# A change to a kernel

A Trainium2 kernel in Tile for eight cores. Each change is traced through the code before it is run; then its result is given, and at the end why.

## The inputs

From the reference program:

~~~python
kernel_name = 'mk_adaln_d1_jaxref_r4_ee35c0'
~~~

The reference program's inputs, by name, type and shape, before any split over the cores:

~~~text
L0_attn_x: bfloat16 [2, 2048, 256]
L0_attn_Wq: bfloat16 [256, 1024]
L0_attn_Wk: bfloat16 [256, 1024]
L0_attn_Wv: bfloat16 [256, 1024]
L0_attn_Wo: bfloat16 [1024, 256]
L0_ffn_g1: bfloat16 [256]
L0_ffn_g2: bfloat16 [256]
L0_ffn_Wq: bfloat16 [256, 256]
L0_ffn_Wkc: bfloat16 [64, 256]
L0_ffn_Wvc: bfloat16 [64, 256]
L0_ffn_Wo: bfloat16 [256, 256]
L0_ffn_Wr: bfloat16 [8, 256]
L0_ffn_expert_bias: bfloat16 [8]
L0_ffn_sW1: bfloat16 [256, 256]
L0_ffn_sW2: bfloat16 [256, 256]
L0_ffn_sW3: bfloat16 [256, 256]
L0_ffn_eW1: bfloat16 [8, 256, 256]
L0_ffn_eW2: bfloat16 [8, 256, 256]
L0_ffn_eW3: bfloat16 [8, 256, 256]
L0_c: bfloat16 [2, 256]
L0_wmod: bfloat16 [256, 1536]
~~~

## The kernel

This version passes the check below.

~~~python
from contextlib import ExitStack
import numpy as np
import ml_dtypes
import concourse.bass as bass
import concourse.tile as tile
from concourse import mybir
from concourse.libnrt import PhysicalAddress, get_dma_mask_from_physical, logical_to_physical_core_id
from concourse.kernels.custom_comms.mesh import tile_mesh_allgather_device
DT = mybir.dt
F32, BF, F16 = DT.float32, DT.bfloat16, DT.float16
AF = mybir.ActivationFunctionType
ALU = mybir.AluOpType
AX = mybir.AxisListType
GROUPS = [list(range(8))]
SAME = all(
    logical_to_physical_core_id(lg, n, trn_type="TRN2") == logical_to_physical_core_id(lg, n + 2, trn_type="TRN2")
    for lg in range(128)
    for n in range(2)
)
ALL = ("core_a", "core_b", "hbm")
def input_shard_spec():
    return {
        "L0_c": ("core_a", None),
        "L0_ffn_eW1": (ALL, None, None),
        "L0_ffn_eW2": (ALL, None, None),
        "L0_ffn_eW3": (ALL, None, None),
    }
def _tables():
    key = np.arange(128)[:, None]
    qry = np.arange(64)[None, :]
    band = np.where((key >= qry) & (key <= qry + 64), 0.0, -1e30).astype(np.float32)
    bt = np.concatenate([band.T, band.T], 0)
    masks = np.tile(bt[None, :, None, :], (8, 1, 8, 1))
    for r in (0, 4):
        masks[r, :, 0, :64] = -1e30
    return masks.reshape(8 * 128, 1024).astype(ml_dtypes.bfloat16)
def kernel(tc, ins, outs):
    nc = tc.nc
    out = outs[0]
    PS = bass.MemoryType.PSUM
    pid = nc.partition_id()
    masks_d = nc.inline_tensor(_tables(), name="band_masks")
    id_d = nc.inline_tensor(np.eye(128, dtype=np.float32), name="ident_f32")
    idb_d = nc.inline_tensor(np.eye(128).astype(ml_dtypes.bfloat16), name="ident_bf")
    sel_np = np.zeros((8, 8, 128), np.float32)
    for e in range(8):
        sel_np[e, e, :] = 1.0
    sel_d = nc.inline_tensor(sel_np.reshape(8, 1024).astype(ml_dtypes.bfloat16), name="sel_rows")
    with ExitStack() as ctx:
        per = ctx.enter_context(tc.tile_pool(name="per", bufs=1))
        T = lambda name, shape, d: per.tile(shape, d, name=name)
        xf = ins["L0_attn_x"].rearrange("b s d -> (b s) d")
        x_u = T("x_u", [128, 5, 256], BF)
        nc.sync.dma_start(
            out=x_u[:, 1:4, :],
            in_=xf[bass.ds(pid * 512 + 64, 384), :].rearrange("(j p) d -> p j d", p=128),
        )
        nc.sync.dma_start(out=x_u[0:64, 4, :], in_=xf[bass.ds(pid * 512 + 448, 64), :])
        nc.sync.dma_start(out=x_u[0:64, 0, :], in_=xf[bass.ds((pid * 512 + 4032) % 4096, 64), :])
        nc.sync.dma_start(out=x_u[64:128, 0, :], in_=xf[bass.ds(pid * 512, 64), :])
        cT = T("cT", [128, 2], BF)
        nc.scalar.dma_start(out=cT[:], in_=ins["L0_c"].rearrange("o (k p) -> p (o k)", p=128))
        wmod = T("wmod", [128, 2, 1536], BF)
        wm_v = ins["L0_wmod"].rearrange("(k p) n -> p k n", p=128)
        id32 = T("id32", [128, 128], F32)
        nc.scalar.dma_start(out=id32[:], in_=id_d[:, :])
        nc.scalar.dma_start(out=wmod[:, :, 0:512], in_=wm_v[:, :, 0:512])
        wqkv = [T("a" + n, [128, 2, 1024], BF) for n in ("Wq", "Wk", "Wv")]
        for q, n, eng in ((2, "Wv", nc.sync), (0, "Wq", nc.scalar), (1, "Wk", nc.sync)):
            eng.dma_start(out=wqkv[q][:], in_=ins["L0_attn_" + n].rearrange("(k p) n -> p k n", p=128))
        idb = T("idb", [128, 128], BF)
        nc.scalar.dma_start(out=idb[:], in_=idb_d[:, :])
        maskT = T("maskT", [128, 8, 128], BF)
        nc.sync.dma_start(
            out=maskT[:], in_=masks_d[bass.ds(pid * 128, 128), :].rearrange("p (b n) -> p b n", b=8)
        )
        eraw = T("eraw", [128, 3, 2, 256], BF)
        for m, n in enumerate(("eW1", "eW3", "eW2")):
            nc.sync.dma_start(
                out=eraw[:, m], in_=ins["L0_ffn_" + n].rearrange("e (k p) n -> p (e k) n", p=128)
            )
        sraw = T("sraw", [128, 5, 2, 256], BF)
        for m, n in enumerate(("sW1", "sW3", "sW2", "Wq", "Wo")):
            nc.sync.dma_start(
                out=sraw[:, m], in_=ins["L0_ffn_" + n].rearrange("(k p) n -> p k n", p=128)
            )
        aWo = T("aWo", [128, 8, 256], BF)
        nc.sync.dma_start(out=aWo[:], in_=ins["L0_attn_Wo"].rearrange("(k p) n -> p k n", p=128))
        x_t = T("x_t", [128, 4, 256], BF)
        nc.sync.dma_start(
            out=x_t[:], in_=xf[bass.ds(pid * 512, 512), :].rearrange("(j p) d -> p j d", p=128)
        )
        nc.sync.dma_start(out=wmod[:, :, 512:1536], in_=wm_v[:, :, 512:1536])
        kvraw = T("kvraw", [128, 256], BF)
        nc.sync.dma_start(out=kvraw[0:64, :], in_=ins["L0_ffn_Wkc"][:, :])
        nc.sync.dma_start(out=kvraw[64:128, :], in_=ins["L0_ffn_Wvc"][:, :])
        wr_raw = T("wr_raw", [8, 256], BF)
        nc.sync.dma_start(out=wr_raw[:], in_=ins["L0_ffn_Wr"][:, :])
        g12 = T("g12", [128, 2, 2], BF)
        nc.sync.dma_start(out=g12[:, 0, :], in_=ins["L0_ffn_g1"].rearrange("(k p) -> p k", p=128))
        nc.sync.dma_start(out=g12[:, 1, :], in_=ins["L0_ffn_g2"].rearrange("(k p) -> p k", p=128))
        ebias = T("ebias", [128, 8], BF)
        nc.sync.dma_start(
            out=ebias[:], in_=ins["L0_ffn_expert_bias"].rearrange("(o e) -> o e", o=1).to_broadcast([128, 8])
        )
        selr = T("selr", [8, 8, 128], BF)
        nc.sync.dma_start(out=selr[:], in_=sel_d.rearrange("p (e q) -> p e q", e=8))
        ewT = T("ewT", [128, 8, 1536], BF)
        swT = T("swT", [128, 5, 2, 256], BF)
        wkT = T("wkT", [128, 2, 128], BF)
        wvT = T("wvT", [128, 2, 64], BF)
        wrT = T("wrT", [128, 2, 8], BF)
        g32 = T("g32", [128, 2, 2], F32)
        modB = T("modB", [128, 4, 256], F32)
        modC = T("modC", [128, 4], F32)
        x1 = T("x1", [128, 4, 256], F32)
        X = T("X", [128, 4, 256], F32)
        oT_hi = T("oT_hi", [128, 8, 512], BF)
        oT_lo = T("oT_lo", [128, 8, 512], BF)
        shift2 = T("shift2", [128, 1], F32)
        nc.vector.memset(shift2[:], -48.0)
        nhalf = T("nhalf", [128, 8], F32)
        nc.vector.memset(nhalf[:], -0.5)
        npre = T("npre", [128, 8], F32)
        nc.gpsimd.tensor_tensor(npre[:, 0:1], nhalf[:, 0:1], nhalf[:, 0:1], ALU.mult)
        eye2 = T("eye2", [128, 64], BF)
        ones = T("ones", [128, 1], F32)
        nc.vector.memset(ones[:], 1.0)
        FIVE = [mybir.EngineType.PE, mybir.EngineType.Activation, mybir.EngineType.DVE, mybir.EngineType.Pool, mybir.EngineType.SP]
        def in_range(den, n, bank):
            ok = T(f"ok{n}", [128, n], F32)
            nc.vector.tensor_scalar(ok[:], den, 1e-25, None, ALU.is_ge)
            nc.vector.scalar_tensor_tensor(ok[:], den, 1e30, ok[:], ALU.is_le, ALU.mult)
            tot = T(f"tot{n}", [128, 1], F32)
            nc.vector.reduce_sum(tot[:], ok[:], axis=AX.X)
            pf = bank([1, 1], F32)
            nc.tensor.matmul(pf[:], tot[:], ones[:], start=True, stop=True)
            cnt = T(f"cnt{n}", [1, 1], DT.int32)
            nc.vector.tensor_scalar(cnt[:], pf[:], 128.0 * n - 0.5, None, ALU.is_le)
            return cnt
        def rsqrt(o, var, eps, w):
            n = var.shape[-1]
            l = w.tile([128, 8], F32, name="lnv")
            nc.vector.tensor_scalar_add(l[:, 0:n], var, eps)
            nc.gpsimd.tensor_tensor(o, l[:, 0:n], nhalf[:, 0:n], ALU.pow)
        kv_mine = T("kv_mine", [128, 1284], BF)
        kv_rest = T("kv_rest", [128, 3, 1284], BF)
        fence = T("fence", [128, 1], F32)
        nc.vector.memset(fence[:], 0.0)
        v16 = kv_mine[:, 1024:1284].bitcast(F16).rearrange("p (j d) -> p j d", d=65)
        def kv_exchange():
            with tc.collective(replica_groups=GROUPS, shared_outs=[kv_rest[:], fence[:]], sems=2) as cc:
                arrived, passed = cc.sems
                met = cc.remote_sem_update_broadcast(passed).ins
                for arm in tc.SwitchCoreId([mybir.EngineType.Pool], n=256 if SAME else 512):
                    rank = arm.logical % 8
                    mine = logical_to_physical_core_id(arm.logical, arm.node_id_4, trn_type="TRN2")
                    free = 0xFFFF
                    for d in (1, 2, 3):
                        mate = (rank // 4) * 4 + (rank + d) % 4
                        ph = logical_to_physical_core_id(arm.logical - rank + mate, arm.node_id_4, trn_type="TRN2")
                        ok = get_dma_mask_from_physical(mine, ph) & free
                        use = sum(1 << e for e in [e for e in range(16) if ok >> e & 1][:5])
                        assert bin(use).count("1") == 5
                        free &= ~use
                        pa = PhysicalAddress.from_phys(ph)
                        cc.remote_dma(
                            kv_rest[:, 3 - d, :], kv_mine[:], remote_sem=arrived, pid=pa.pnc, routing_id=pa.rid,
                            dma_engine_mask=use,
                        )
                cc.wait_inc(arrived, 15, acquire=[kv_rest[:]])
                cc.wait_inc(passed, met.remote_sem_inc(), acquire=[fence[:]])
        ENG = {mybir.EngineType.PE, mybir.EngineType.Activation, mybir.EngineType.DVE}
        with (
            tc.tile_pool(name="w1", bufs=2) as wk,
            tc.tile_pool(name="pA", bufs=1, space=PS) as pp,
        ):
            two = lambda t: pp.tile([128, 2, 512], F32, name=t)
            one = lambda t: pp.tile([128, 512], F32, name=t)
            with tc.tile_pool(name="a1", bufs=1) as a1, tc.manual_schedule(engines=ENG):
                warm = wk.tile([128, 1], F32, name="warm")
                nc.scalar.activation(warm[:], shift2[:], AF.Exp)
                st = wk.tile([128, 5, 6], F32, name="st")
                mv = wk.tile([128, 5, 2], F32, name="mv")
                nc.vector.memset(mv[:], 1.0)
                for j in (1, 2, 3, 4, 0):
                    n = 128 if j < 4 else 64
                    nc.vector.bn_stats(st[0:n, j, :], x_u[0:n, j, :])
                    nc.vector.bn_aggr(mv[0:n, j, :], st[0:n, j, :])
                rs = wk.tile([128, 5], F32, name="rs")
                rsqrt(rs[:], mv[:, :, 1], 1e-5, wk)
                c32 = wk.tile([128, 2], F32, name="c32")
                nc.vector.tensor_copy(c32[:], cT[:])
                s32 = wk.tile([128, 2], F32, name="s32")
                nc.scalar.activation(s32[:], c32[:], AF.Exp, scale=-1.0)
                nc.vector.tensor_scalar_add(s32[:], s32[:], 1.0)
                nc.vector.reciprocal(s32[:], s32[:])
                nc.vector.tensor_mul(s32[:], s32[:], c32[:])
                s3 = wk.tile([128, 2, 3], BF, name="s3")
                for i in range(3):
                    nc.vector.tensor_copy(s3[:, :, i], s32[:])
                    if i < 2:
                        nc.vector.tensor_sub(s32[:], s32[:], s3[:, :, i])
                sB = a1.tile([128, 2, 3, 128], BF, name="sB")
                nc.gpsimd.tensor_copy(sB[:], s3[:].unsqueeze(3).to_broadcast([128, 2, 3, 128]))
                pc = one("tr")
                for q in range(4):
                    for k in range(2):
                        nc.tensor.matmul(
                            pc[:, 4 * q : 4 * q + 3], wmod[:, k, q * 128 : q * 128 + 128], s3[:, k, :],
                            start=(k == 0), stop=(k == 1),
                        )
                xn = a1.tile([128, 5, 256], F32, name="xn")
                h32 = xn[:].rearrange("p a b -> p (a b)")[:, 0:1152].rearrange("p (k n) -> p k n", k=2)
                h_hi = a1.tile([128, 2, 576], BF, name="h_hi")
                h_lo = a1.tile([128, 2, 576], BF, name="h_lo")
                hp = [two("A"), two("B")]
                for j in range(5):
                    n = 128 if j < 4 else 64
                    nc.vector.tensor_scalar(
                        xn[0:n, j, :], x_u[0:n, j, :], mv[0:n, j, 0:1], rs[0:n, j : j + 1], ALU.subtract, ALU.mult
                    )
                    for k in range(2):
                        dst = hp[k][:, 0, j * 128 : j * 128 + 128] if j < 4 else hp[k][:, 1, 0:64]
                        nc.tensor.transpose(dst, xn[0:n, j, k * 128 : k * 128 + 128], id32[0:n, 0:n])
                pcv = pc[:, 0:16].rearrange("p (q t) -> p q t", t=4)[:, :, 0:3]
                nc.vector.reduce_sum(modC[:], pcv, axis=AX.X)
                nc.vector.tensor_scalar_add(modC[:, 2:4], modC[:, 2:4], 1.0)
                for k in range(2):
                    flat = hp[k][:].rearrange("p a b -> p (a b)")[:, 0:576]
                    nc.scalar.activation(
                        h32[:, k, :], flat, AF.Identity, scale=modC[:, 2 + k : 3 + k], bias=modC[:, k : k + 1]
                    )
                    nc.vector.tensor_copy(h_hi[:, k, :], h32[:, k, :])
                    nc.vector.tensor_sub(h_lo[:, k, :], h32[:, k, :], h_hi[:, k, :])
                nc.gpsimd.memset(v16[:, :, 64:65], 1.0)
                v_hi = a1.tile([128, 5, 16, 65], BF, name="v_hi")
                v_lo = a1.tile([128, 5, 16, 64], BF, name="v_lo")
                vo_hi = a1.tile([128, 4, 16, 65], BF, name="vo_hi")
                vo_lo = a1.tile([128, 4, 16, 64], BF, name="vo_lo")
                nc.gpsimd.memset(v_hi[:, :, :, 64:65], 1.0)
                for j in range(5):
                    n = 128 if j < 4 else 64
                    pv = two("CAB"[j % 3])
                    for half in range(2):
                        i = 0
                        for hh in (h_hi, h_lo):
                            for k in range(2):
                                nc.tensor.matmul(
                                    pv[0:n, half, :], hh[:, k, j * 128 : j * 128 + n],
                                    wqkv[2][:, k, half * 512 : half * 512 + 512], start=(i == 0), stop=(i == 3),
                                )
                                i += 1
                    src = pv[0:n].rearrange("p a (h d) -> p (a h) d", d=64)
                    nc.scalar.copy(v_hi[0:n, j, :, 0:64], src)
                    nc.vector.tensor_sub(v_lo[0:n, j], src, v_hi[0:n, j, :, 0:64])
                for j in range(4):
                    nc.sync.dma_start(out=vo_hi[0:64, j], in_=v_hi[64:128, j])
                    nc.sync.dma_start(out=vo_hi[64:128, j], in_=v_hi[0:64, j + 1])
                    nc.sync.dma_start(out=vo_lo[0:64, j], in_=v_lo[64:128, j])
                    nc.sync.dma_start(out=vo_lo[64:128, j], in_=v_lo[0:64, j + 1])
                nc.gpsimd.tensor_copy(g32[:], g12[:])
                ew_mine = a1.tile([128, 3, 2, 256], BF, name="ew_mine")
                def transpose_w(dst, src):
                    pt = pp.tile([128, 2, 256], BF, name="tr")
                    for a in range(2):
                        for b in range(2):
                            nc.tensor.transpose(
                                pt[:, b, a * 128 : a * 128 + 128], src[:, a, b * 128 : b * 128 + 128], idb[:]
                            )
                    nc.vector.tensor_copy(dst, pt[:])
                def transpose_small():
                    pt = pp.tile([128, 2, 256], BF, name="tr")
                    for b in range(2):
                        nc.tensor.transpose(pt[:, b, 0:128], kvraw[:, b * 128 : b * 128 + 128], idb[:])
                        nc.tensor.transpose(pt[:, b, 128:136], wr_raw[:, b * 128 : b * 128 + 128], idb[0:8, 0:8])
                    nc.vector.tensor_copy(wkT[:, :, 0:64], pt[:, :, 0:64])
                    nc.vector.tensor_copy(wkT[:, :, 64:128], pt[:, :, 0:64])
                    nc.vector.tensor_copy(wvT[:], pt[:, :, 64:128])
                    nc.vector.tensor_copy(wrT[:], pt[:, :, 128:136])
                nc.gpsimd.tensor_copy(eye2[0:64, :], idb[0:64, 0:64])
                nc.gpsimd.tensor_copy(eye2[64:128, :], idb[64:128, 64:128])
                fill = [lambda m=m: transpose_w(ew_mine[:, m], eraw[:, m]) for m in range(3)]
                fill += [lambda m=m: transpose_w(swT[:, m], sraw[:, m]) for m in range(5)] + [transpose_small]
                Q, K, PT, OT = {}, {}, {}, {}
                def proj(p):
                    cs = slice(p * 128, p * 128 + 128)
                    pq = one("pq")
                    i = 0
                    for hh in (h_hi, h_lo):
                        for k in range(2):
                            nc.tensor.matmul(pq[:], wqkv[0][:, k, cs], hh[:, k, 64:576], start=(i == 0), stop=(i == 3))
                            i += 1
                    pk = two("A")
                    for half in range(2):
                        i = 0
                        for hh in (h_hi, h_lo):
                            for k in range(2):
                                nc.tensor.matmul(
                                    pk[:, half, 0:288], wqkv[1][:, k, cs], hh[:, k, half * 288 : half * 288 + 288],
                                    start=(i == 0), stop=(i == 3),
                                )
                                i += 1
                    q_hi = wk.tile([128, 512], BF, name="q_hi")
                    q_lo = wk.tile([128, 512], BF, name="q_lo")
                    nc.scalar.copy(q_hi[:], pq[:])
                    nc.vector.tensor_sub(q_lo[:], pq[:], q_hi[:])
                    k_hi = wk.tile([128, 576], BF, name="k_hi")
                    k_lo = wk.tile([128, 576], BF, name="k_lo")
                    kh2 = lambda t: t[:].rearrange("p (a b) -> p a b", a=2)
                    nc.scalar.copy(kh2(k_hi), pk[:, :, 0:288])
                    nc.vector.tensor_sub(kh2(k_lo), pk[:, :, 0:288], kh2(k_hi))
                    Q[p], K[p] = (q_hi, q_lo), (k_hi, k_lo)
                def scores(p):
                    (q_hi, q_lo), (k_hi, k_lo) = Q[p], K[p]
                    S = two("B")
                    for b in range(8):
                        bs = slice(b * 64, b * 64 + 64)
                        ks = slice(b * 64, b * 64 + 128)
                        for ti in range(4):
                            for a in range(2):
                                r = slice(64 * a, 64 * a + 64)
                                lhs, rhs = (
                                    (maskT[r, b, :], eye2[r, :]),
                                    (k_hi[r, ks], q_hi[r, bs]),
                                    (k_hi[r, ks], q_lo[r, bs]),
                                    (k_lo[r, ks], q_hi[r, bs]),
                                )[ti]
                                nc.tensor.matmul(
                                    S[:, a, bs], lhs, rhs, start=(ti == 0), stop=(ti == 3), skip_group_check=True
                                )
                    P = wk.tile([128, 2, 512], F32, name="P")
                    nc.scalar.activation(P[:], S[:], AF.Exp, scale=0.125)
                    P_hi = P[:].rearrange("p a b -> p (a b)").bitcast(BF).rearrange("p (a b t) -> p a b t", a=2, t=2)[:, :, :, 1]
                    P_lo = wk.tile([128, 2, 512], BF, name="P_lo")
                    nc.gpsimd.tensor_sub(P_lo[:], P[:], P_hi)
                    PT[p] = (P_hi, P_lo)
                def av(p):
                    P_hi, P_lo = PT[p]
                    O = two("C")
                    for a in range(2):
                        h = 2 * p + a
                        for b2 in range(4):
                            for ti in range(3):
                                for par in range(2):
                                    b = 2 * b2 + par
                                    vh = (vo_hi if par else v_hi)[:, b2, h, :]
                                    vl = (vo_lo if par else v_lo)[:, b2, h, :]
                                    r = slice(64 * par, 64 * par + 64)
                                    bs = slice(b * 64, b * 64 + 64)
                                    lhs, rhs = ((P_hi, vh), (P_hi, vl), (P_lo, vh))[ti]
                                    w = 64 if ti == 1 else 65
                                    nc.tensor.matmul(
                                        O[r, a, b2 * 65 : b2 * 65 + w], lhs[:, a, bs], rhs,
                                        start=(ti == 0), stop=(ti == 2), skip_group_check=True,
                                    )
                    Ov = O[:, :, 0:260].rearrange("p a (i d) -> p a i d", d=65)
                    rd = wk.tile([128, 2, 4, 1], F32, name="rd")
                    nc.vector.reciprocal(rd[:], Ov[:, :, :, 64:65])
                    o32 = wk.tile([128, 4, 2, 64], F32, name="o32")
                    for a in range(2):
                        nc.vector.tensor_mul(
                            o32[:, :, a, :], Ov[:, a, :, 0:64], rd[:, a].to_broadcast([128, 4, 64])
                        )
                    OT[p] = o32
                def otr(p):
                    pt2 = one("tr")
                    for i in range(4):
                        nc.tensor.transpose(
                            pt2[:, i * 128 : i * 128 + 128], OT[p][:, i].rearrange("p a d -> p (a d)"), id32[:]
                        )
                    nc.scalar.copy(oT_hi[:, p, :], pt2[:])
                    nc.vector.tensor_sub(oT_lo[:, p, :], pt2[:], oT_hi[:, p, :])
                for it in range(11):
                    if it < 8:
                        proj(it)
                    if it < len(fill):
                        fill[it]()
                    if 0 <= it - 1 < 8:
                        scores(it - 1)
                    if 0 <= it - 2 < 8:
                        av(it - 2)
                    if 0 <= it - 3 < 8:
                        otr(it - 3)
                    if it == 8:
                        pm = two("A")
                        for half in range(2):
                            i = 0
                            for k in range(2):
                                for t in range(3):
                                    nc.tensor.matmul(
                                        pm[:, half, :], sB[:, k, t, :],
                                        wmod[:, k, 512 + half * 512 : 1024 + half * 512],
                                        start=(i == 0), stop=(i == 5),
                                    )
                                    i += 1
                        nc.scalar.copy(modB[:], pm[:].rearrange("p a (s d) -> p (a s) d", d=256))
                        nc.vector.tensor_scalar_add(modB[:, 2, :], modB[:, 2, :], 1.0)
                        for s in (0, 3):
                            sg = wk.tile([128, 256], F32, name="sg")
                            nc.vector.tensor_scalar(sg[:], modB[:, s, :], 0.0, 2.0, ALU.is_ge, ALU.mult)
                            nc.scalar.activation(modB[:, s, :], modB[:, s, :], AF.Abs)
                            nc.vector.tensor_scalar(modB[:, s, :], modB[:, s, :], 0.25, None, ALU.max)
                            nc.vector.scalar_tensor_tensor(
                                modB[:, s, :], sg[:], -1.0, modB[:, s, :], ALU.add, ALU.mult
                            )
                    if it == 2:
                        tile_mesh_allgather_device(
                            tc, ewT[:], ew_mine[:].rearrange("p m k n -> p (m k n)"), "R p f -> S p R f",
                            replica_groups=GROUPS,
                        )
            with tc.tile_pool(name="a2", bufs=1) as a1, tc.manual_schedule(engines=ENG):
                mv2 = a1.tile([128, 4, 2], F32, name="mv2")
                st2 = a1.tile([128, 4, 6], F32, name="st2")
                ms = a1.tile([128, 4], F32, name="ms")
                rs2 = a1.tile([128, 4], F32, name="rs2")
                rs3 = a1.tile([128, 4], F32, name="rs3")
                n_hi = a1.tile([128, 2, 512], BF, name="n_hi")
                n_lo = a1.tile([128, 2, 512], BF, name="n_lo")
                np_ = [one("pq"), one("tr")]
                xr = [a1.tile([128, 256], F32, name=f"xr{i}") for i in range(4)]
                def ln_a(i):
                    px = two("ABCA"[i])
                    n = 0
                    for p in range(8):
                        for oo in (oT_hi, oT_lo):
                            nc.tensor.matmul(
                                px[:, 0, 0:256], oo[:, p, i * 128 : i * 128 + 128], aWo[:, p, :],
                                start=(n == 0), stop=(n == 15),
                            )
                            n += 1
                    nc.vector.tensor_mul(x1[:, i, :], px[:, 0, 0:256], modB[:, 0, :])
                    nc.vector.tensor_add(x1[:, i, :], x1[:, i, :], x_t[:, i, :])
                    nc.vector.bn_stats(st2[:, i, :], x1[:, i, :])
                    nc.vector.bn_aggr(mv2[:, i, :], st2[:, i, :])
                    rsqrt(rs2[:, i : i + 1], mv2[:, i, 1:2], 1e-5, wk)
                def ln_b(i):
                    t = wk.tile([128, 256], F32, name="lt")
                    nc.vector.scalar_tensor_tensor(
                        t[:], x1[:, i, :], mv2[:, i, 0:1], modB[:, 2, :], ALU.subtract, ALU.mult
                    )
                    nc.vector.scalar_tensor_tensor(
                        X[:, i, :], t[:], rs2[:, i : i + 1], modB[:, 1, :], ALU.mult, ALU.add
                    )
                    junk = wk.tile([128, 256], F32, name="junk")
                    nc.scalar.activation(
                        junk[:], X[:, i, :], AF.Square, scale=1.0 / 16.0, accum_out=ms[:, i : i + 1]
                    )
                def ln_c(i):
                    rsqrt(rs3[:, i : i + 1], ms[:, i : i + 1], 1e-6, wk)
                def ln_d(i):
                    nc.vector.tensor_scalar(xr[i][:], X[:, i, :], rs3[:, i : i + 1], None, ALU.mult)
                    for k in range(2):
                        nc.tensor.transpose(
                            np_[k][:, i * 128 : i * 128 + 128], xr[i][:, k * 128 : k * 128 + 128], id32[:]
                        )
                for i in range(8):
                    if i < 4:
                        ln_a(i)
                    if 0 <= i - 1 < 4:
                        ln_b(i - 1)
                    if 0 <= i - 2 < 4:
                        ln_c(i - 2)
                    if 0 <= i - 3 < 4:
                        ln_d(i - 3)
                for k in range(2):
                    nc.scalar.activation(n_hi[:, k, :], np_[k][:], AF.Copy, scale=g32[:, 0, k : k + 1])
                    nc.vector.scalar_tensor_tensor(
                        n_lo[:, k, :], np_[k][:], g32[:, 0, k : k + 1], n_hi[:, k, :], ALU.mult, ALU.subtract
                    )
                def proj2(dst, w, cols):
                    i = 0
                    for hh in (n_hi, n_lo):
                        for k in range(2):
                            nc.tensor.matmul(dst, w[:, k, cols], hh[:, k, :], start=(i == 0), stop=(i == 3))
                            i += 1
                pk2 = two("B")
                proj2(pk2[:, 0, :], wkT, slice(0, 128))
                pv2 = two("C")
                for j in range(4):
                    i = 0
                    for hh in (n_hi, n_lo):
                        for k in range(2):
                            nc.tensor.matmul(
                                pv2[:, 0, j * 64 : j * 64 + 64], hh[:, k, j * 128 : j * 128 + 128], wvT[:, k, :],
                                start=(i == 0), stop=(i == 3),
                            )
                            i += 1
                nc.scalar.copy(kv_mine[:, 0:512], pk2[:, 0, :])
                nc.vector.tensor_sub(kv_mine[:, 512:1024], pk2[:, 0, :], kv_mine[:, 0:512])
                nc.scalar.copy(v16[:, :, 0:64], pv2[:, 0, 0:256].rearrange("p (j d) -> p j d", d=64))
                kv_exchange()
                q2_hi = T("q2_hi", [128, 2, 512], BF)
                q2_lo = T("q2_lo", [128, 2, 512], BF)
                for m in range(2):
                    pq2 = two("AB"[m])
                    proj2(pq2[:, 0, :], swT[:, 3], slice(m * 128, m * 128 + 128))
                    nc.scalar.copy(q2_hi[:, m, :], pq2[:, 0, :])
                    nc.vector.tensor_sub(q2_lo[:, m, :], pq2[:, 0, :], q2_hi[:, m, :])
        late = ctx.enter_context(tc.tile_pool(name="late", bufs=1))
        L_ = lambda name, shape, d: late.tile(shape, d, name=name)
        o2 = L_("o2", [128, 2, 4, 128], F16)
        X2 = L_("X2", [128, 4, 256], F32)
        R = L_("R", [128, 4, 256], F32)
        xfT = L_("xfT", [128, 2, 512], F16)
        xfl = L_("xfl", [128, 2, 512], F16)
        combT = L_("combT", [8, 512], BF)
        id16 = L_("id16", [128, 128], F16)
        efull = L_("efull", [128, 16], F32)
        nc.gpsimd.tensor_copy(id16[:], idb[:])
        nc.gpsimd.memset(efull[:], float(np.e))
        res = [L_(f"res{h}", [128, 512], BF) for h in range(2)]
        gat = [L_(f"gat{h}", [128, 8, 512], BF) for h in range(2)]
        den2 = L_("den2", [128, 2, 8], F32)
        KV = [kv_mine[:, :]] + [kv_rest[:, d, :] for d in range(3)]
        of = out.rearrange("b s d -> (b s) d").rearrange("(r i p) d -> p r i d", i=4, p=128)
        with (
            tc.tile_pool(name="w2", bufs=4) as wk,
            tc.tile_pool(name="wg", bufs=1) as wg,
            tc.tile_pool(name="pg", bufs=2, space=PS) as pg,
        ):
            gl = lambda shape, d: pg.tile(shape, d, name="gl")
            def glue(h):
                hs = slice(h * 256, h * 256 + 256)
                hi = slice(2 * h, 2 * h + 2)
                g = {}
                t = lambda name, shape, d=F32: wg.tile(shape, d, name=name)
                def s0():
                    pt = gl([128, 2, 2, 128], F16)
                    for i in range(2):
                        for k in range(2):
                            nc.tensor.transpose(pt[:, i, k, :], o2[:, k, 2 * h + i, :], id16[:])
                    g["oT"] = t("oT", [128, 2, 2, 128], F16)
                    nc.vector.tensor_copy(g["oT"][:], pt[:])
                def s1():
                    px = gl([128, 2, 256], F32)
                    for i in range(2):
                        for k in range(2):
                            nc.tensor.matmul(
                                px[:, i, :], g["oT"][:, i, k, :], swT[:, 4, k, :], start=(k == 0), stop=(k == 1)
                            )
                    nc.vector.tensor_add(X2[:, hi, :], px[:], X[:, hi, :])
                    ms = t("ms", [128, 2])
                    for i in range(2):
                        junk = t("junk", [128, 256])
                        nc.scalar.activation(
                            junk[:], X2[:, 2 * h + i, :], AF.Square, scale=1.0 / 16.0, accum_out=ms[:, i : i + 1]
                        )
                    nc.gpsimd.tensor_mul(R[:, hi, :], X2[:, hi, :], modB[:, 3:4, :].to_broadcast([128, 2, 256]))
                    nc.gpsimd.tensor_add(R[:, hi, :], R[:, hi, :], x1[:, hi, :])
                    g["ms"] = ms
                def s1b():
                    g["rs"] = t("rs", [128, 2])
                    rsqrt(g["rs"][:], g["ms"][:], 1e-6, wg)
                def s1c():
                    xr = t("xr", [128, 2, 256])
                    for i in range(2):
                        nc.vector.tensor_scalar(
                            xr[:, i, :], X2[:, 2 * h + i, :], g["rs"][:, i : i + 1], None, ALU.mult
                        )
                    g["xr"] = xr
                def s2():
                    pn = gl([128, 2, 256], F32)
                    for i in range(2):
                        for k in range(2):
                            nc.tensor.transpose(
                                pn[:, k, i * 128 : i * 128 + 128], g["xr"][:, i, k * 128 : k * 128 + 128], id32[:]
                            )
                    for k in range(2):
                        gk = g32[:, 1, k : k + 1]
                        nc.vector.tensor_scalar(xfT[:, k, hs], pn[:, k, :], gk, None, ALU.mult)
                        nc.vector.scalar_tensor_tensor(
                            xfl[:, k, hs], pn[:, k, :], gk, xfT[:, k, hs], ALU.mult, ALU.subtract
                        )
                def s3():
                    lg = gl([128, 2, 8], F32)
                    for i in range(2):
                        n = 0
                        for xx in (xfT, xfl):
                            for k in range(2):
                                c = h * 256 + i * 128
                                nc.tensor.matmul(
                                    lg[:, i, :], xx[:, k, c : c + 128], wrT[:, k, :], start=(n == 0), stop=(n == 3)
                                )
                                n += 1
                    L = t("L", [128, 2, 8])
                    nc.vector.tensor_add(L[:], lg[:], ebias[:].unsqueeze(1).to_broadcast([128, 2, 8]))
                    mx = t("mx", [128, 2, 1])
                    nc.vector.reduce_max(mx[:], L[:], axis=AX.X)
                    nc.vector.tensor_sub(L[:], L[:], mx[:].to_broadcast([128, 2, 8]))
                    Le = t("Le", [128, 2, 8])
                    nc.gpsimd.tensor_tensor(
                        Le[:], efull[:].rearrange("p (a b) -> p a b", a=2), L[:], ALU.pow
                    )
                    g["L"] = Le
                def s3b():
                    L = g["L"]
                    sm = t("sm", [128, 2, 1])
                    nc.vector.reduce_sum(sm[:], L[:], axis=AX.X)
                    nc.vector.reciprocal(sm[:], sm[:])
                    nc.vector.tensor_mul(L[:], L[:], sm[:].to_broadcast([128, 2, 8]))
                    t8 = t("t8", [128, 2, 8])
                    for i in range(2):
                        nc.vector.max(t8[:, i, :], L[:, i, :])
                    dw = t("dw", [128, 2, 1])
                    nc.vector.tensor_sub(dw[:], t8[:, :, 0:1], t8[:, :, 1:2])
                    w2_ = t("w2_", [128, 2, 1])
                    nc.gpsimd.tensor_tensor(w2_[:], efull[:, 0:2].unsqueeze(2), dw[:], ALU.pow)
                    g["t8"], g["w2"], g["dw"] = t8, w2_, dw
                def s3c():
                    L, t8, w2_, dw = g["L"], g["t8"], g["w2"], g["dw"]
                    bc = lambda v: v.to_broadcast([128, 2, 8])
                    comb = t("comb", [128, 2, 8])
                    nc.vector.tensor_scalar_add(w2_[:], w2_[:], 1.0)
                    nc.vector.reciprocal(w2_[:], w2_[:])
                    nc.vector.tensor_scalar(dw[:], w2_[:], -2.0, 1.0, ALU.mult, ALU.add)
                    nc.vector.tensor_tensor(comb[:], L[:], bc(t8[:, :, 0:1]), ALU.is_equal)
                    nc.vector.tensor_mul(comb[:], comb[:], bc(dw[:]))
                    nc.vector.tensor_add(comb[:], comb[:], bc(w2_[:]))
                    nc.vector.tensor_tensor(L[:], L[:], bc(t8[:, :, 1:2]), ALU.is_ge)
                    nc.vector.tensor_mul(comb[:], comb[:], L[:])
                    g["comb"] = comb
                def s4():
                    pct = gl([8, 256], F32)
                    for i in range(2):
                        nc.tensor.transpose(pct[:, i * 128 : i * 128 + 128], g["comb"][:, i, :], id32[:])
                    nc.vector.tensor_copy(combT[:, hs], pct[:])
                return dict(s0=s0, s1=s1, s1b=s1b, s1c=s1c, s2=s2, s3=s3, s3b=s3b, s3c=s3c, s4=s4)
            G0, G1 = glue(0), glue(1)
            with (
                tc.tile_pool(name="ps2", bufs=2, space=PS) as pb,
                tc.tile_pool(name="po2", bufs=1, space=PS) as po,
                tc.manual_schedule(engines=ENG),
            ):
                plan0 = {2: ("s0",), 4: ("s1",), 6: ("s1b", "s1c"), 8: ("s2",), 10: ("s3",), 12: ("s3b",), 14: ("s3c",), 16: ("s4",)}
                for h in range(2):
                    hs = slice(h * 256, h * 256 + 256)
                    O2 = po.tile([128, 2, 512], F32, name="O2")
                    Ps = {}
                    def sc2(kt):
                        src = KV[kt // 4]
                        kc = (kt % 4) * 128
                        S = pb.tile([128, 2, 2, 256], F32, name="S2")
                        for m in range(2):
                            for ti, (ko, qq) in enumerate(((0, q2_hi), (0, q2_lo), (512, q2_hi))):
                                for a in range(2):
                                    r = slice(64 * a, 64 * a + 64)
                                    nc.tensor.matmul(
                                        S[:, a, m, :], src[r, ko + kc : ko + kc + 128], qq[r, m, hs],
                                        start=(ti == 0), stop=(ti == 2),
                                    )
                        P = wk.tile([128, 2, 2, 256], BF, name="P2")
                        nc.scalar.activation(P[:], S[:], AF.Exp, scale=0.125, bias=shift2[:, 0:1])
                        Ps[kt] = P
                    def av2(kt):
                        P = Ps[kt]
                        vv = KV[kt // 4][:, 1024:1284].bitcast(F16)[:, (kt % 4) * 65 : (kt % 4) * 65 + 65]
                        for a in range(2):
                            for m in range(2):
                                for i in range(2):
                                    n = 2 * m + i
                                    nc.tensor.matmul(
                                        O2[:, a, n * 65 : n * 65 + 65], P[:, a, m, i * 128 : i * 128 + 128], vv,
                                        start=(kt == 0 and n == 0), stop=(kt == 15), skip_group_check=True,
                                    )
                    for kt in range(0, 18, 2):
                        for j in (kt, kt + 1):
                            if j < 16:
                                sc2(j)
                        for j in (kt - 2, kt - 1):
                            if j >= 0:
                                av2(j)
                        if h == 1:
                            for name in plan0.get(kt, ()):
                                G0[name]()
                    Ov = O2[:, :, 0:260].rearrange("p a (m i d) -> p a m i d", i=2, d=65)
                    rd = wk.tile([128, 2, 2, 2], F32, name="rd2")
                    nc.vector.reciprocal(rd[:], Ov[:, :, :, :, 64])
                    nc.vector.tensor_copy(den2[:, h].rearrange("p (a m i) -> p a m i", a=2, m=2), Ov[:, :, :, :, 64])
                    o2v = o2[:, :, 2 * h : 2 * h + 2, :].rearrange("p m i (a d) -> p a m i d", a=2)
                    for a in range(2):
                        for m in range(2):
                            nc.vector.tensor_mul(
                                o2v[:, a, m], Ov[:, a, m, :, 0:64], rd[:, a, m].unsqueeze(2).to_broadcast([128, 2, 64])
                            )
            with (
                tc.tile_pool(name="ph", bufs=2, space=PS) as ph,
                tc.tile_pool(name="py", bufs=2, space=PS) as py,
                tc.manual_schedule(engines=ENG),
            ):
                order = [8] + list(range(8))
                gs, cbs = {}, {}
                Ys = [py.tile([128, 2, 256], F32, name="Y") for _ in range(2)]
                def weights(e):
                    if e == 8:
                        return swT[:, 0], swT[:, 1], swT[:, 2]
                    v = ewT[:, e, :].rearrange("p (m k n) -> p m k n", m=3, k=2)
                    return v[:, 0], v[:, 1], v[:, 2]
                def combine(h, e):
                    cb = gl([128, 2, 256], F32)
                    for j in range(2):
                        nc.tensor.matmul(
                            cb[:, j, :], selr[:, e + j, :], combT[:, h * 256 : h * 256 + 256], start=True, stop=True
                        )
                    if (h, e) not in cbs:
                        cbs[h, e] = cbs[h, e + 1] = wk.tile([128, 2, 256], BF, name="cbs")
                    nc.scalar.copy(cbs[h, e][:], cb[:])
                def hidden(h, e):
                    W1, W3, _ = weights(e)
                    hh = ph.tile([128, 2, 2, 256], F32, name="hh")
                    for w, W in enumerate((W1, W3)):
                        for f in range(2):
                            for k in range(2):
                                nc.tensor.matmul(
                                    hh[:, w, f, :], W[:, k, f * 128 : f * 128 + 128],
                                    xfT[:, k, h * 256 : h * 256 + 256], start=(k == 0), stop=(k == 1),
                                )
                    sl = wk.tile([128, 2, 256], BF, name="sl")
                    nc.scalar.activation(sl[:], hh[:, 0], AF.Silu)
                    if e != 8:
                        nc.vector.tensor_mul(sl[:], sl[:], cbs[h, e][:, e % 2 : e % 2 + 1, :].to_broadcast([128, 2, 256]))
                    if (h, e) not in gs:
                        gs[h, e] = wk.tile([128, 2, 256], BF, name="gg")
                    nc.vector.tensor_mul(gs[h, e][:], hh[:, 1], sl[:])
                def down(h, e):
                    W2 = weights(e)[2]
                    gg = gs[h, e]
                    for i in range(2):
                        for k in range(2):
                            nc.tensor.matmul(
                                Ys[h][:, i, :], gg[:, k, i * 128 : i * 128 + 128], W2[:, k, :],
                                start=(e == 8 and k == 0 and i == 0), stop=(e == 7 and k == 1),
                                skip_group_check=True,
                            )
                def finish(h):
                    ff = wk.tile([128, 2, 256], F32, name="ff")
                    rv = res[h][:].rearrange("p (i d) -> p i d", d=256)
                    nc.vector.tensor_mul(ff[:], Ys[h][:], modB[:, 3:4, :].to_broadcast([128, 2, 256]))
                    nc.vector.tensor_add(rv, ff[:], R[:, 2 * h : 2 * h + 2, :])
                def send(h):
                    tile_mesh_allgather_device(tc, gat[h][:], res[h][:], "R p f -> S p R f", replica_groups=GROUPS)
                    for q in range(2):
                        for r in range(4 * q, 4 * q + 4):
                            nc.sync.dma_start(
                                out=of[:, r, 2 * h : 2 * h + 2],
                                in_=gat[h][:, r, :].rearrange("p (i d) -> p i d", d=256),
                            )
                def experts(h, n):
                    if n % 2 == 1 and n < 8:
                        combine(h, n - 1)
                    if n < 9:
                        hidden(h, order[n])
                    if n:
                        down(h, order[n - 1])
                def exact_attention2():
                    q2h, q2l = (t[:].rearrange("p m n -> p (m n)") for t in (q2_hi, q2_lo))
                    o2f = o2[:].rearrange("p m i d -> p (m i d)")
                    with tc.For_i(0, 1024, 128) as c:
                        qc = wg.tile([128, 2, 128], BF, name="eq")
                        nc.vector.tensor_copy(qc[:, 0, :], q2h[:, bass.ds(c, 128)])
                        nc.vector.tensor_copy(qc[:, 1, :], q2l[:, bass.ds(c, 128)])
                        for a in range(2):
                            r = slice(64 * a, 64 * a + 64)
                            SS = [ph.tile([128, 2, 2, 256], F32, name="hh") for _ in range(2)]
                            mx = wg.tile([128, 2], F32, name="emx")
                            for z in range(2):
                                for y in range(2):
                                    src = KV[2 * z + y]
                                    for ti, (qq, ko) in enumerate(((0, 0), (0, 512), (1, 0))):
                                        nc.tensor.matmul(
                                            SS[z][:, y], qc[r, qq, :], src[r, ko : ko + 512],
                                            start=(ti == 0), stop=(ti == 2),
                                        )
                                nc.vector.reduce_max(
                                    mx[:, z : z + 1], SS[z][:].rearrange("p a b c -> p (a b c)"), axis=AX.X
                                )
                            nm = wg.tile([128, 1], F32, name="enm")
                            nc.vector.tensor_max(nm[:], mx[:, 0:1], mx[:, 1:2])
                            nc.vector.tensor_scalar(nm[:], nm[:], -0.125, None, ALU.mult)
                            P = wg.tile([128, 2, 1024], BF, name="eP")
                            PT_ = wg.tile([128, 16, 128], BF, name="ePT")
                            for z in range(2):
                                nc.scalar.activation(
                                    P[:, z, :], SS[z][:].rearrange("p a b c -> p (a b c)"), AF.Exp, scale=0.125,
                                    bias=nm[:, 0:1],
                                )
                                pt = gl([128, 8, 128], BF)
                                for y in range(8):
                                    nc.tensor.transpose(pt[:, y, :], P[:, z, y * 128 : y * 128 + 128], idb[:])
                                nc.vector.tensor_copy(PT_[:, 8 * z : 8 * z + 8, :], pt[:])
                            O = gl([128, 65], F32)
                            for kt in range(16):
                                vv = KV[kt // 4][:, 1024:1284].bitcast(F16)[:, (kt % 4) * 65 : (kt % 4) * 65 + 65]
                                nc.tensor.matmul(O[:], PT_[:, kt, :], vv, start=(kt == 0), stop=(kt == 15))
                            rd = wg.tile([128, 1], F32, name="erd")
                            nc.vector.reciprocal(rd[:], O[:, 64:65])
                            nc.vector.tensor_scalar(
                                o2f[:, bass.ds(c + 64 * a, 64)], O[:, 0:64], rd[:, 0:1], None, ALU.mult
                            )
                bad2 = in_range(den2[:].rearrange("p a b -> p (a b)"), 16, gl)
                redo2 = nc.values_load(bad2[0:1, 0:1], engines=FIVE, min_val=0, max_val=1)
                plan1 = {3: ("s0",), 4: ("s1",), 5: ("s1b",), 6: ("s1c", "s2"), 7: ("s3",), 8: ("s3b",), 9: ("s3c",)}
                for n in range(10):
                    if n == 3:
                        with tc.If(redo2 > 0):
                            exact_attention2()
                            for step in G0.values():
                                step()
                            for j in range(3):
                                experts(0, j)
                    experts(0, n)
                    for name in plan1.get(n, ()):
                        G1[name]()
                finish(0)
                send(0)
                for n in range(10):
                    experts(1, n)
                    if n == 0:
                        G1["s4"]()
                finish(1)
                send(1)
~~~

## The check

Each version is built for the chip and then run in the instruction-level simulator with its race detector on. The run must end, and the outputs must be finite and agree with the reference within bounds. A version can fail by a data race, a semaphore race, a deadlock, NaN or inf, wrong values, a read of memory that it has not written, or a refusal by the build. The simulator fills memory that was never written with NaN and refuses most reads of bytes that still belong to an earlier tile. Tile gives a tile its slot at its first write; tiles of one tag take their slots in the order in which the code first writes them, while other ready work may be reordered; a deadlock over slots is found when the kernel is built.

## Change 1, to the kernel above

~~~diff
--- before.py
+++ after.py
@@ -799,23 +799,21 @@
                             )
                 bad2 = in_range(den2[:].rearrange("p a b -> p (a b)"), 16, gl)
                 redo2 = nc.values_load(bad2[0:1, 0:1], engines=FIVE, min_val=0, max_val=1)
-                plan1 = {3: ("s0",), 4: ("s1",), 5: ("s1b",), 6: ("s1c", "s2"), 7: ("s3",), 8: ("s3b",), 9: ("s3c",)}
+                plan1 = {0: ("s0",), 1: ("s1",), 2: ("s1b",), 3: ("s1c", "s2"), 4: ("s3",), 6: ("s3b",), 7: ("s3c",), 8: ("s4",)}
                 for n in range(10):
-                    if n == 3:
-                        with tc.If(redo2 > 0):
-                            exact_attention2()
-                            for step in G0.values():
-                                step()
-                            for j in range(3):
-                                experts(0, j)
                     experts(0, n)
                     for name in plan1.get(n, ()):
                         G1[name]()
+                with tc.If(redo2 > 0):
+                    exact_attention2()
+                    for G in (G0, G1):
+                        for step in G.values():
+                            step()
+                    for n in range(10):
+                        experts(0, n)
                 finish(0)
                 send(0)
                 for n in range(10):
                     experts(1, n)
-                    if n == 0:
-                        G1["s4"]()
                 finish(1)
                 send(1)
~~~

### Trace

1. The hunk, part by part.
- `plan1` moves every `G1` step earlier (s0 at n=0, s1 at 1, s1b at 2, s1c and s2 at 3, s3 at 4, s3b at 6, s3c at 7) and adds s4 at n=8. It touches `wg` tags oT, ms, junk, rs, lnv, xr, L, mx, Le, sm, t8, dw, w2_ and comb (bufs=1), the PSUM tag `gl` (bufs=2), and columns 256:512 of `xfT`, `xfl` and `combT`.
- The `if n == 3` block leaves the loop. `tc.If(redo2 > 0)` now stands after all ten trips.
- The If body now runs both glues and `experts(0, n)` for n=0..9 instead of j=0..2. It touches `gs`, `cbs`, `sl`, `hh`, `Ys[0]`, `combT`, `xfT`, `xfl`, `X2` and `R`.
- `G1["s4"]()` after `experts(1, 0)` is removed, replaced by the plan entry at n=8.

2. Do the earlier `G1` steps read anything not yet made? s0 reads `o2[:, k, 2 + i, :]`, written by the h=1 `tensor_mul` lines at the end of the attention loop, which precede this block in code order. s1 reads `swT`, `X`, `modB` and `x1`, all long finished. s1b reads `g["ms"]` from s1, s1c reads `g["rs"]`, s2 reads `g["xr"]`, s3 reads `xfT` and `xfl` from s2, s3b reads `g["L"]`, s3c reads `g["t8"]`, and s4 reads `g["comb"]`. Trips 0,1,2,3,3,4,6,7,8 keep that order. `experts(1, ·)` first reads `combT[:, 256:512]` in `combine(1, 0)` at n=1 of the second loop, after s4. Nothing is read early, and every name is bound.

3. Do the single-slot `wg` tiles conflict? `t` makes a fresh tile at each call, so s0 of G1 takes the oT slot once G0's oT has had its last read, in G0's s1. A rerun in the If makes a fresh oT again, and `g["oT"]` is rebound before s1 reads it. The same holds for ms, rs, xr, L, Le, t8, w2_, dw and comb: each rerun step rebinds its own name before the next step uses it. No `wg` tile from the first run is reached by the second. That question closes on `g["oT"] = t("oT", ...)` and its like.

4. Are `sl` and `hh` kept across the If? `hidden` does `hh = ph.tile(...)` and `sl = wk.tile(...)` at every call, with no cache. Each `hh` is last read by the `tensor_mul` into `gs[h, e]`, so two slots rotate. No hold on either tag.

5. `cbs` is cached: `if (h, e) not in cbs: cbs[h, e] = cbs[h, e + 1] = wk.tile(..., name="cbs")`. First run for h=0: n=1 makes the tile for e=0,1; n=3 for 2,3; n=5 for 4,5; n=7 for 6,7. That is four tiles. Pool `w2` has `bufs=4`. In the If, `combine(0, 0)` finds the key and rewrites the first tile, so all four stay live through the If. Four tiles in four slots fit exactly; the first `cbs` of h=1 comes after the If. This one does not block by itself.

6. `gs` is cached likewise: `if (h, e) not in gs: gs[h, e] = wk.tile([128, 2, 256], BF, name="gg")`. With `order = [8, 0, 1, ..., 7]`, the first run makes:
- n=0: gs[0,8], slot 1
- n=1: gs[0,0], slot 2
- n=2: gs[0,1], slot 3
- n=3: gs[0,2], slot 4
- n=4: gs[0,3], no free slot unless one of the four is released
- n=5..8: gs[0,4] to gs[0,7]

Nine tiles of tag `gg` against four slots.

7. When is gs[0,8] released? Its accesses are the write in `hidden(0, 8)` at n=0, the read in `down(0, 8)` at n=1, and, in the If, `experts(0, 0)` which calls `hidden(0, 8)` again. There the key is already in `gs`, so no new tile is made: the line `nc.vector.tensor_mul(gs[h, e][:], hh[:, 1], sl[:])` writes the old tile, and `down(0, 8)` at the If's n=1 reads it. A tile's release depends on all its accessors, so slot 1 is not free before the If. gs[0,0], gs[0,1] and gs[0,2] have the same fate through the If's n=1, 2 and 3.

8. Could the earlier version have shared this hold? There the If stood at n=3 and reran only j=0,1,2, touching gs[0,8], gs[0,0] and gs[0,1]. Three tiles were live at the If, gs[0,2] was made after it, and gs[0,3] at n=4 took slot 1, whose last accessors were the If and the earlier `down`. That placement kept at most four live. The moved If removes that bound.

9. Can the scheduler get round it? Running the If before n=4 would be needed to free slot 1. But the If body also rewrites gs[0,3] to gs[0,7] and rereads them, and those tiles have their first writes in the loop at n=4..8. An If is scheduled as one unit, so none of its body can go ahead alone. In addition `manual_schedule(engines=ENG)` covers PE, Activation and DVE, and the DVE write of gs[0,3] precedes the If in code order. So gs[0,3] waits for a slot, the slot waits for the If, and the If waits behind gs[0,3]. The cycle is closed whatever value `redo2` takes at run time, because the accesses inside the If are traced in any case.

10. The rest, briefly. `Ys[0]` is restarted in the rerun by `start=(e == 8 and k == 0 and i == 0)`. The Trainium skill's PSUM page says that such a first matmul clears the written-bits of the whole 2 KiB bank, and [2, 256] fp32 is exactly one bank, so the i=1 half overwrites too. `finish(0)` comes after the If and reads the corrected sum. The rerun of both glues before the experts would be consistent in value. `gl` has two slots, and each of its tiles dies within its own step. None of these is met before the slot wait.

11. Weighing: the finding is the nine cached `gg` tiles, all held until the moved If, in four slots. It is certain on every schedule and is found when slots are assigned, before any simulation. The forecast is a deadlock reported by the build at the fifth `gg` tile.

Verdict before the run: it deadlocks (chance of passing: 3 in 100).

### Result

The version deadlocked.

~~~text
concourse.bass_interp.DeadlockException: Deadlock detected!
Tile gg_3652 (needed by I-3653, InstTensorTensor from kernel.py::724) is waiting for a slot of tag 'gg' (without tag= or offset=, a tile's tag is its name) of pool 'w2' (bufs=4); all of that tag's slots are held by gg_3538, gg_3564, gg_3595, gg_3622.
If the tiles on a line above must be live at the same time, raise bufs= for their tag or give some of them another tag.
Core 0, ins I-3668, InstTensorTensor from kernel.py::587 deadlocked waiting for instruction I-3653, InstTensorTensor from kernel.py::724 to start in instruction I-3668
Core 0, ins I-3670, InstTensorReduce from kernel.py::589 deadlocked waiting for instruction I-3668, InstTensorTensor from kernel.py::587 to complete in instruction I-3670
Core 0, ins I-3671, InstTensorTensor from kernel.py::590 deadlocked waiting for instruction I-3668, InstTensorTensor from kernel.py::587 to complete in instruction I-3671
Core 0, ins I-3671, InstTensorTensor from kernel.py::590 deadlocked waiting for instruction I-3670, InstTensorReduce from kernel.py::589 to complete in instruction I-3671
Core 0, ins I-3673, InstTensorTensor from kernel.py::592 deadlocked waiting for instruction I-3671, InstTensorTensor from kernel.py::590 to complete in instruction I-3673
Core 0, ins I-3690, InstTensorTensor from kernel.py::721 deadlocked waiting for instruction I-3671, InstTensorTensor from kernel.py::590 to start in instruction I-3690
Core 0, ins I-3692, InstTensorTensor from kernel.py::724 deadlocked waiting for instruction I-3690, InstTensorTensor from kernel.py::721 to complete in instruction I-3692
Core 0, ins I-3692, InstTensorTensor from kernel.py::724 deadlocked waiting for instruction I-3653, InstTensorTensor from kernel.py::724 to start in instruction I-3692
Core 0, ins I-3693, InstMatmult from kernel.py::730 deadlocked waiting for instruction I-3653, InstTensorTensor from kernel.py::724 to complete in instruction I-3693
[cut]
~~~

## Trying a fix

Steps 6, 7 and 9 found it: gg_3538, gg_3564, gg_3595 and gg_3622 fill the four `gg` slots while gg_3652 waits. The rerun can stop reaching the first run's `gg` tiles: emptying `gs` inside the If does that, since no `gg` tile now crosses the join.

~~~diff
--- before.py
+++ after.py
@@ -807,4 +807,5 @@
                 with tc.If(redo2 > 0):
                     exact_attention2()
+                    gs.clear()
                     for G in (G0, G1):
                         for step in G.values():
~~~

Each first-run `gg` tile now ends at its `down`, so at most two are live, and the rerun's nine fresh tiles rotate the same way inside the If. `exact_attention2` already makes tiles there. The four `cbs` tiles stay cached and fill their four slots exactly; the fifth comes after the If. Remaining risk is a fault hidden by the deadlock, in slot handling of the longer If or in the earlier `G1` steps; steps 2, 3 and 10 make that small. Chance of passing: 90 in 100.

The patched version passed the check.

The run confirms that emptying `gs` ends the slot wait and that the moved `plan1` steps and If build and pass together; no run tested either alone, and the patched version was not run on a chip. The patch cures the fault, adds no order and gives up no part of the change. Nothing printed shows that the If's body ran. `cbs` is still cached and fits with no slot to spare, so a fifth pair before the If would need the same clearing, a higher `bufs=` or another tag.

## Why change 1 failed

The rule that decides the case comes from the trace and the message: a tile keeps its slot until its last accessor, and accesses inside an If count whether or not its body runs.

In the passing kernel the If stood at n=3 and reran only j=0,1,2, so no later `gg` tile was reached by it and at most three were live at once, in four slots.

On a chip. The build stops while the instructions are being ordered, so no program exists and nothing reaches a chip.

The trace in hindsight. Steps 6, 7 and 9 decided it, and their counts hold.

Step 7 is false in one detail: it says that gs[0,0], gs[0,1] and gs[0,2] are held "through the If's n=1, 2 and 3". Those are the trips of their rewrites by `hidden`; `down(h, order[n - 1])` reads them at n=2, 3 and 4. The cycle is unaffected.

The count of four `cbs` tiles in step 5 is borne out: the patched version leaves them cached and passes. Its pass also agrees with steps 2 and 3 on the moved glue steps and the single-slot tiles in the build. Nothing printed shows that the If's body ran, so the pass does not test the values of the rerun in step 10. No step rested on left-out lines.

To carry over. When a block that touches earlier tiles again is moved later or widened, list each tile that it reaches through a kept name, list or dictionary, and count how many of its tag stay live up to that block against `bufs`.
